# A change to a kernel

A Trainium2 kernel in raw Bass for eight cores. Each change is traced through the code before it is run; then its result is given, and at the end why.

## The inputs

The reference program's inputs, by name, type and shape, before any split over the cores:

~~~text
x: float32 [2, 1024, 256]
cond_1024: float32 [2, 256]
L0_cond_W: float32 [512, 512]
L0_cond_W_b: float32 [512]
L0_cond_U: float32 [512, 256]
L0_cond_U_b: float32 [256]
L0_attn_Wq: float32 [1024, 128]
L0_attn_Wk: float32 [256, 128]
L0_attn_Wv: float32 [256, 128]
L0_attn_Wo: float32 [256, 1024]
L0_attn_q_phase_angle: float32 [16]
L0_attn_alibi_log_slopes: float32 [16]
L0_cond2_W1: float32 [256, 256]
L0_cond2_b1: float32 [256]
L0_cond2_W2: float32 [256, 256]
L0_cond2_b2: float32 [256]
L0_ffn_Wg: float32 [8, 256]
L0_ffn_bg: float32 [8]
L0_ffn_W1: float32 [8, 64, 256]
L0_ffn_W2: float32 [8, 256, 64]
~~~

## The kernel

This version passes the check below. Parts that the changes do not touch are left out, as marked.

~~~python
from contextlib import ExitStack
import concourse.bass as bass
import numpy as np
from concourse import mybir
F32 = mybir.dt.float32
F16 = mybir.dt.float16
U32 = mybir.dt.uint32
I32 = mybir.dt.int32
ACT = mybir.ActivationFunctionType
ALU = mybir.AluOpType
AX = mybir.AxisListType
P = 128
B, T, D = 2, 1024, 256
CORES = 8
STRIPES = CORES // B
ROWS = T // STRIPES
KT = D // P
G3 = 3 * D
GT = G3 // P
WSCALE = 64.0
STEPS = 16
CHUNKS = T // STEPS
QUAD = 4
# ... lines 24 to 30 stand in the diff
REP = HEADS // GROUPS
INNER = HEADS * HD
IC = INNER // P
NB = T // P
KEY_CHUNKS = P // STEPS
QW = P // STRIPES
HALF_T = T // 2
SCORE_SCALE = HD ** -0.5
POS_SCALE = 16.0
PEAK_SCALE = 32.0
MASKED, MASK_STEP = -60000.0, 32.0
RING = 4
LAG = 3
ROUND = 1.5 * 2.0 ** 23
TURN = (6.28125, 0.0019340515136718750, 2 * np.pi - 6.28125 - 0.0019340515136718750)
PI_BELOW = 3.1415925
EXPERTS, RANK = 8, 64
ER = EXPERTS * RANK
MT = ER // P
QB = ROWS // P
FFN_SCALE = 2.0
TOK, POS = 0, 1
class Kept:
    pass
class Programs:
    def __init__(self, sync, pool, act, dve, pe):
        self.sync, self.pool, self.act, self.dve, self.pe = sync, pool, act, dve, pe
def build(nc, ins, out):
    with ExitStack() as ctx:
        def sb(name, shape, dt=F32):
            return ctx.enter_context(nc.sbuf_tensor(name, shape, dt))
        kept = Kept()
        kept.ident = sb("ident", [P, P])
        kept.ident16, kept.ident_less = sb("ident16", [P, P], F16), sb("ident_less", [P, P], F16)
        kept.big_ident, kept.ident_by_key = sb("big_ident", [P, P], F16), sb("ident_by_key", [P, P], F16)
        kept.hist_hi, kept.hist_lo = (sb(name, [P, KT, NB, STEPS, KEY_CHUNKS], F16) for name in ("hist_hi", "hist_lo"))
        kept.stripe_is = sb("stripe_is", [P, STRIPES])
        kept.x_rows = sb("x_rows", [P, KT, ROWS])
        kept.wq_hi, kept.wq_lo = sb("wq_hi", [P, INNER], F16), sb("wq_lo", [P, INNER], F16)
        kept.wkv_hi, kept.wkv_lo = sb("wkv_hi", [P, 2, GROUPS * HD], F16), sb("wkv_lo", [P, 2, GROUPS * HD], F16)
        kept.woT_hi, kept.woT_lo = sb("woT_hi", [P, IC, D], F16), sb("woT_lo", [P, IC, D], F16)
        kept.w1_hi, kept.w1_lo = sb("w1_hi", [P, KT, ER], F16), sb("w1_lo", [P, KT, ER], F16)
        kept.wg_hi, kept.wg_lo = sb("wg_hi", [P, KT, EXPERTS], F16), sb("wg_lo", [P, KT, EXPERTS], F16)
        kept.w2T_hi, kept.w2T_lo = sb("w2T_hi", [P, MT, D], F16), sb("w2T_lo", [P, MT, D], F16)
        kept.bg_wide = sb("bg_wide", [P, EXPERTS])
        kept.gate = sb("gate", [P, KT])
        kept.spread = sb("spread", [64, ER], F16)
        kept.expert_no = sb("expert_no", [P, EXPERTS])
        kept.mask_q = sb("mask_q", [P, P], F16)
        kept.mask_k = sb("mask_k", [P, QW], F16)
        kept.wo_raw, kept.w1_raw, kept.w2_raw = sb("wo_raw", [P, IC, D]), sb("w1_raw", [P, KT, ER]), sb("w2_raw", [P, MT, D])
        kept.wg_raw = sb("wg_raw", [P, KT, EXPERTS])
        kept.select = sb("select", [P, STRIPES, P], F16)
        kept.q_a = sb("q_a", [P, GROUPS, NB, REP, QW], F16)
        kept.k_a = sb("k_a", [P, GROUPS, T], F16)
        kept.v_hi, kept.v_lo = sb("v_hi", [P, NB, GROUPS, 2 * HD], F16), sb("v_lo", [P, NB, GROUPS, 2 * HD], F16)
        with ExitStack() as phase:
            recurrence = gru_phase(nc, phase, ctx, ins, kept)
        with ExitStack() as phase:
            attention = attention_phase(nc, phase, ctx, out, kept)
        loaded = ctx.enter_context(nc.semaphore("loaded"))
        block = ctx.enter_context(nc.Block())
        @block.sync
        def _(sp):
            recurrence.sync(sp)
            sp.sem_inc(loaded, 1)
            attention.sync(sp)
        @block.gpsimd
        def _(pool):
            recurrence.pool(pool)
            pool.wait_ge(loaded, 1)
            attention.pool(pool)
        @block.scalar
        def _(act):
            recurrence.act(act)
            act.wait_ge(loaded, 1)
            attention.act(act)
        @block.vector
        def _(dve):
            recurrence.dve(dve)
# ... lines 111 to 117 left out
def gru_phase(nc, ctx, sems, ins, kept):
# ... lines 119 to 328 left out
        for to, name in ((ident_in_time, "big_ident"), (mask_q_in_time, "mask_q")):
            sp.dma_start(to[:, :], ins[name]).then_inc(keys_in, 16)
        for to, name in ((kept.big_ident, "big_ident"), (kept.mask_k, "mask_k"), (kept.spread, "spread")):
# ... lines 332 to 620 left out
    def run_dve(dve):
# ... lines 622 to 879 left out
        def compare_off():
            ratio = (SMALL / (AGREE * UP)) ** 2
# ... lines 882 to 926 left out
        def compare():
# ... lines 928 to 933 left out
            V.tensor_scalar(apart[:, :], worst[:, :], AGREE ** 2, None, ALU.is_gt).then_inc(counted, 1)
# ... lines 935 to 1267 left out
def attention_phase(nc, ctx, sems, out, kept):
# ... lines 1269 to 1306 left out
    mine_sums, mine_set = sem("mine_sums"), sem("mine_set")
    late_split = sem("late_split")
    LATE_PARTS = 1 + IC + 2 * KT + MT
    side_sums, side_hi, side_lo, side_copied = sem("side_sums"), sem("side_hi"), sem("side_lo"), sem("side_copied")
# ... lines 1311 to 1398 left out
    def run_act(act):
        A = nc.scalar.activation
        A(table_out[:, :], ident[:, 0:1], ACT.Exp)
        def side_high(j):
            kind, n, c = sides[j]
            bank = banks[SIDE_BANK[j]]
            act.wait_ge(side_sums, j + 1)
# ... lines 1406 to 1474 left out
    def run_dve(dve):
        V = nc.vector
        V.memset(weight_split16[:, :, :], 0.0)
        dve.wait_ge(mine_sums, 1)
# ... lines 1479 to 1568 left out
        V.scalar_tensor_tensor(out=logits[:, :, :], in0=l_bank[:, 0:QB * EXPERTS].rearrange("p (q e) -> p q e", q=QB), scalar=1 / WSCALE,
                               in1=kept.bg_wide[:, :].rearrange("p (a e) -> p a e", a=1).broadcast_to((P, QB, EXPERTS)),
                               op0=ALU.mult, op1=ALU.add).then_inc(router, 1)
        dve.wait_ge(router, 1)
        for q in range(QB):
            last = V.max(top[:, q, :], logits[:, q, :])
        last.then_inc(router, 1)
        dve.wait_ge(router, 2)
        V.tensor_tensor(margin[:, :], top[:, :, 0], top[:, :, 1], ALU.subtract).then_inc(margin_set, 1)
        for q in range(QB):
            last = V.max_index(top_no[:, q, :], top[:, q, :], logits[:, q, :])
        last.then_inc(router, 1)
        dve.wait_ge(router, 3)
        V.tensor_copy(top_no32[:, :, :], top_no[:, :, 0:2]).then_inc(router, 1)
        dve.wait_ge(router, 4)
        for q in range(QB):
            for n, to in enumerate((first, second)):
                last = V.tensor_scalar(to[:, q, :], kept.expert_no[:, :], top_no32[:, q, n:n + 1], FFN_SCALE / 2, ALU.is_equal, ALU.mult)
        last.then_inc(router, 1)
        dve.wait_ge(router, 5)
        V.tensor_tensor(lead[:, :, :], first[:, :, :], second[:, :, :], ALU.subtract).then_inc(router, 1)
        V.tensor_tensor(either[:, :, :], first[:, :, :], second[:, :, :], ALU.add).then_inc(router, 1)
        dve.wait_ge(router, 7)
        dve.wait_ge(tanh_set, 1)
        for to, done in ((weight_split16[:, :, 0:EXPERTS], weight_hi_set), (weight, weight_hi_set)):
            for q in range(QB):
                last = V.scalar_tensor_tensor(out=to[:, q, :], in0=lead[:, q, :], scalar=tanh[:, q:q + 1], in1=either[:, q, :],
                                              op0=ALU.mult, op1=ALU.add)
            last.then_inc(done, 1)
        dve.wait_ge(weight_hi_set, 2)
        V.tensor_tensor(weight_split16[:, :, LOW_ROW:LOW_ROW + EXPERTS], weight[:, :, :], weight_split16[:, :, 0:EXPERTS], ALU.subtract
                        ).then_inc(weight_split, 1)
        for q in range(QB):
            dve.wait_ge(h_set, q + 1)
            dve.wait_ge(weight_sums, q + 1)
            V.tensor_tensor(mixed[:, q, :, :], by_tile(w_bank[q], MT), hidden[:, q, :, :], ALU.mult).then_inc(mixed_set, 1)
        for q in range(QB):
            dve.wait_ge(mixed_hi_set, q + 1)
            V.tensor_tensor(mixed_lo[:, q, :, :], mixed[:, q, :, :], mixed_hi[:, q, :, :], ALU.subtract).then_inc(mixed_split, 1)
        for q in range(QB):
            at = slice(P * q, P * (q + 1))
            dve.wait_ge(out_sums, q + 1)
            V.scalar_tensor_tensor(out=outT[:, :, at], in0=by_tile(out_bank[q], KT), scalar=1 / WSCALE, in1=x1T[:, :, at],
                                   op0=ALU.mult, op1=ALU.add).then_inc(out_set, 1)
    def side_products(pe, j):
        MM = nc.tensor.matmul
        kind, n, c = sides[j]
        bank = banks[SIDE_BANK[j]]
        blocks = slice(HALF_NB * c, HALF_NB * (c + 1))
        if j >= AHEAD:
            pe.wait_ge(side_lo, parts_before[bank_before(j) + 1])
            if SIDE_AT_TILE[j] >= PER_GROUP:
                pe.wait_ge(att_set, 8)
        if kind == "k":
            cols = slice(P * n, P * (n + 1))
            for i, (w, h) in enumerate(((kept.wkv_hi, hist_hi), (kept.wkv_lo, hist_hi), (kept.wkv_hi, hist_lo))):
                mm = MM(bank[:, :], w[:, 0, cols], h[:, POS, blocks, :, :].rearrange("p b l j -> p (b l j)"), start=i == 0, stop=i == 2)
        elif kind == "q":
            pe.wait_ge(mine_set, 2)
            for pair in range(2):
                cols = slice(REP * HD * n + P * pair, REP * HD * n + P * (pair + 1))
                for i, (w, h) in enumerate(((kept.wq_hi, mine_hi), (kept.wq_lo, mine_hi), (kept.wq_hi, mine_lo))):
                    mm = MM(bank[:, :].rearrange("p (b a i) -> p a b i", a=2, b=NB)[:, pair, :, :], w[:, cols], h[:, :], start=(pair == 0 and i == 0), stop=True,
                            skip_group_check=True)
        else:
            for a in range(2):
                for i, (h, w) in enumerate(((hist_hi, kept.wkv_hi), (hist_hi, kept.wkv_lo), (hist_lo, kept.wkv_hi))):
                    mm = MM(bank[:, GROUPS * HD * a:GROUPS * HD * (a + 1)], h[:, TOK, 2 * n + a, :, :].rearrange("p l j -> p (l j)"), w[:, 1, :], start=(a == 0 and i == 0), stop=True,
                            skip_group_check=True)
        mm.then_inc(side_sums, 1)
    def own_queries(pe):
        for h, hist in enumerate((hist_hi, hist_lo)):
            for s in range(STRIPES):
                mm = nc.tensor.matmul(mine_bank[:, ROWS * h:ROWS * (h + 1)].rearrange("p (b j a) -> p b a j", b=NB, j=KEY_CHUNKS), kept.select[:, s, :],
                                      hist[:, POS, :, s::STRIPES, :], start=(h == 0 and s == 0), stop=True,
                                      skip_group_check=True)
        mm.then_inc(mine_sums, 1)
    def first_keys(pe):
        side_products(pe, 0)
    def first_products(pe):
        own_queries(pe)
        first_keys(pe)
    def forget_products(pe):
        pe.sem_inc(mine_sums, -1)
        pe.sem_inc(side_sums, -1)
    kept.own_queries, kept.first_keys, kept.first_products, kept.forget_products = own_queries, first_keys, first_products, forget_products
    def run_pe(pe):
        MM, turn = nc.tensor.matmul, nc.tensor.transpose
        def side(j):
            side_products(pe, j)
        def bank_of(turn_no):
            if turn_no >= 2:
                kind, i = turns[turn_no - 2]
                pe.wait_ge(*((peak_done, i + 1) if kind == "max" else (row_set, i + 1)))
            return m_bank[turn_no % 2]
        def maximum(i):
            g, qb, c = maxima[i]
            if i % PER_MAX in (0, HALF_NB):
                pe.wait_ge(side_hi, parts_before[needs(g, qb // HALF_NB) + 1])
            dst, width = bank_of(turns.index(("max", i))), max_width(i)
            masked = c == qb // HALF_NB
            mm = MM(dst[:, 0:width], q_a[0:67, g, qb, :, :].rearrange("p h i -> p (h i)"), k_a[0:67, g, HALF_T * c:HALF_T * c + width],
                    start=True, stop=True, skip_group_check=True)
            if masked:
                mm = MM(dst[:, width - P:width], big_ident[:, :], kept.mask_q[:, :], start=False, stop=True, skip_group_check=True)
            mm.then_inc(peak_sums, 1)
        def row(i):
            g, half = divmod(i, 2)
            pe.wait_ge(peak_set, i + 1)
            dst = bank_of(turns.index(("row", i)))
            for b in range(HALF_NB):
                qb = HALF_NB * half + b
                mm = MM(dst[0:1, P * b:P * (b + 1)], peak16[:, g, qb:qb + 1], ident16[:, :],
                        start=b == 0, stop=True, skip_group_check=True)
            mm.then_inc(row_turned, 1)
        def score(t):
            g, half, kb = tiles[t]
            if kb == 0:
                pe.wait_ge(row_set, 2 * g + half + 1)
            if kb == 0:
                pe.wait_ge(side_copied, copies_before[needs(g, half) + 1])
            if t >= 2:
                pe.wait_ge(probs_set, t - 1)
            dst = tile_view(s_bank[t % 2], t)
            keys, queries = slice(P * kb, P * (kb + 1)), slice(HALF_NB * half + first_block(t), HALF_NB * (half + 1))
            masked = kb >= HALF_NB * half
            MM(dst, k_a[0:97, g, keys], q_a[0:97, g, queries, :, :].rearrange("p b h i -> p (b h i)"), start=True, stop=False)
            mm = MM(dst, k_b[:, g, keys], q_b[:, g, queries, :, :].rearrange("p b h i -> p (b h i)"), start=False, stop=True)
            if masked:
                mm = MM(dst[:, 0:P], ident_by_key[:, :], kept.mask_k[:, :].rearrange("p (a q) -> p a q", a=1).broadcast_to((P, REP, QW)),
                        start=False, stop=True, skip_group_check=True)
            mm.then_inc(scores, 1)
        def use(t):
            g, half, kb = tiles[t]
            r = t % RING
            if t % PER_GROUP == 0 and g >= 2:
                pe.wait_ge(att_set, 8 * (g - 1))
            if g == 0 and kb % 2 == 0:
                pe.wait_ge(side_lo, parts_before[sides.index(("v", max(kb // 2, half), 0)) + 1])
            if kb == 0 and g:
                pe.wait_ge(side_lo, parts_before[max(j for j, i in enumerate(SIDE_BANK) if i == 4 + 2 * (g % 2) + half and SIDE_AT_TILE.get(j, 0) <= t) + 1])
            pe.wait_ge(probs_split, t + 1)
            dst = o_bank[g % 2][half][:, P * first_block(t):]
            for i, (p, v) in enumerate(((probs_hi, v_hi), (probs_hi, v_lo), (probs_lo, v_hi))):
                mm = MM(dst, v[:, kb, g, :], tile_view(p[r], t), start=(kb == 0 and i == 0), stop=True, skip_group_check=True)
            mm.then_inc(probs_used, 1)
        def outputs(g, q):
            at = slice(P * q, P * (q + 1))
            pe.wait_ge(*((att_split, 2 * g + q + 1) if g < GROUPS - 1 else (last_split, q + 1)))
            for m in range(KT):
                for c in (2 * g, 2 * g + 1):
                    for i, (w, a) in enumerate(((kept.woT_hi, att_hi), (kept.woT_lo, att_hi), (kept.woT_hi, att_lo))):
                        mm = MM(by_tile(y_bank[q], KT)[:, m, :], w[:, c, P * m:P * (m + 1)], a[:, c, at],
                                start=(g == 0 and m == 0 and c == 0 and i == 0), stop=True, skip_group_check=True)
            if g == GROUPS - 1:
                mm.then_inc(y_sums, 1)
        def mixture(q):
            at = slice(P * q, P * (q + 1))
            pe.wait_ge(f_split, q + 1)
            for k in range(KT):
                for n, (f, w) in enumerate(((f_hi, kept.wg_hi), (f_hi, kept.wg_lo), (f_lo, kept.wg_hi))):
                    mm = MM(l_bank[:, EXPERTS * q:EXPERTS * (q + 1)], f[:, k, at], w[:, k, :], start=(q == 0 and k == 0 and n == 0), stop=True,
                            skip_group_check=True)
            if q == QB - 1:
                mm.then_inc(logit_sums, 1)
            for m in range(MT):
# ... lines 1735 to 1850 left out
~~~

## The check

Each version is built for the chip and then run in the instruction-level simulator with its race detector on. The run must end, and the outputs must be finite and agree with the reference within bounds. A version can fail by a data race, a semaphore race, a deadlock, NaN or inf, wrong values, a read of memory that it has not written, or a refusal by the build. The simulator fills memory that was never written with NaN and refuses most reads of bytes that still belong to an earlier tile.

## Change 1, to the kernel above

~~~diff
--- before.py
+++ after.py
@@ -24,7 +24,7 @@
 HALVES = 2
 FINE, FINE_CHUNKS = STEPS // HALVES, HALVES * CHUNKS
 PASSES = 3
-AGREE = 2.0 ** -16
+AGREE = 2.0 ** -21
 SMALL = 1.5 * 2.0 ** -6
 UP = 1024.0
 HEADS, GROUPS, HD = 16, 4, 64
@@ -1649,6 +1649,8 @@
         own_queries(pe)
         first_keys(pe)
     def forget_products(pe):
+        pe.wait_ge(mine_sums, 1)
+        pe.wait_ge(side_sums, 1)
         pe.sem_inc(mine_sums, -1)
         pe.sem_inc(side_sums, -1)
     kept.own_queries, kept.first_keys, kept.first_products, kept.forget_products = own_queries, first_keys, first_products, forget_products
~~~

### Trace

1. The diff has two hunks.
 - Hunk 1: `AGREE` goes from 2^-16 to 2^-21. Printed readers are `ratio` in `compare_off` and the immediate `AGREE ** 2` in `compare`. No shape, bank or tag depends on it in the printed lines.
 - Hunk 2: `forget_products` gains two PE waits, on `mine_sums` and `side_sums`, ahead of the two `sem_inc(..., -1)` lines. It allocates nothing.

2. The constants after hunk 1. `AGREE ** 2` is 2^-42, about 2.3e-13, a normal fp32 immediate. In `compare_off`, `AGREE * UP` is 2^-11 and `SMALL` is 1.5 * 2^-6, so `ratio` is (1.5 * 2^5)^2 = 2304, where it was 2.25. Both are finite and nothing is divided by zero. `V.tensor_scalar(apart..., ALU.is_gt)` keeps its operands, so the build sees an ordinary instruction.

3. What the smaller threshold does. `worst > 2^-42` is true more often than `worst > 2^-32`, so `apart` is set more often. The name `forget_products` and its decrements suggest that a disagreement discards speculative first products and repeats work. The branch itself lies in lines left out. Could a tighter test give worse values? A stricter acceptance can only reject results that the old test took. The repeat's own accuracy is not printed, so no failure follows from the visible lines.

4. Can the new waits be met? `first_products` calls `own_queries`, which ends in `mm.then_inc(mine_sums, 1)`, then `first_keys`, i.e. `side_products(pe, 0)`, which ends in `mm.then_inc(side_sums, 1)`. For j = 0 the lines under `if j >= AHEAD` are skipped if AHEAD is at least 1 (its definition is left out), and kind "k" would wait on nothing else. The "q" kind would wait `mine_set`, 2, which comes after the DVE's `mine_sums` wait. Whether `sides[0]` is a "k" is not printed, but the name `first_keys` says so. With both issued earlier on PE, each semaphore reaches 1 from matmuls already on the same queue, and neither wait depends on another engine.

5. Is the decrement ordered without the waits? The Trainium skill's PSUM page says that sequencer-only instructions wait for earlier ones to be dispatched, not completed, while an increment on a matmul fires on its completion. So `sem_inc(side_sums, -1)` could run while the matmul was in flight, which would take the value below 0. With the wait the order is 0, 1, 0 on every schedule. The wait on `side_sums` therefore closes that gap: it keeps the `side_sums` decrement behind the first key product.

6. Could a consumer see the first value 1 before it is taken back? `run_dve` of attention begins with a memset and then `dve.wait_ge(mine_sums, 1)`, and ACT's `side_high` with `act.wait_ge(side_sums, j + 1)`. Both follow the recurrence programs: ACT runs `recurrence.act(act)` and then waits `loaded`; DVE runs `recurrence.dve(dve)` first. If work is repeated, those engines are still in the recurrence when PE forgets, provided that the repeat makes them depend on PE after it. The ordering lines are left out. The new waits delay the decrement slightly, by one matmul's completion, so the window can only matter if no later PE work gates DVE and ACT.

7. Rewriting the banks on a repeat. `own_queries` opens with `start=(h == 0 and s == 0)`, and `side_products` opens with `start=i == 0`. The start clears the bits of the whole bank, so discarded sums are overwritten rather than added to. MATMULs run in program order, so the second set lands after the first. After it, `mine_sums` and `side_sums` are again 1, and the later thresholds `j + 1` still count correctly.

8. Could `forget_products` run twice, or without products? A second call without an issue would now hang on value 0, where the old code would have tried to take the value below 0. That old state would have broken `mine_sums` for DVE as well, so a design that balances the calls is the only one in which the decrement makes sense. The call sites are left out.

9. Weighing. No operand, space or bank rule is touched. The remaining risks are a repeat path exercised more often than before (C or F), and an unbalanced call (D), each resting on unprinted lines. The riskiest new access is the wait on `side_sums`, closed by `mm.then_inc(side_sums, 1)` on the same queue. The forecast is that the version passes.

Verdict before the run: it passes the check (chance of passing: 69 in 100).

### Result

The version passed the check.

## Why change 1 passed

A near version failed with a semaphore race:

~~~text
SemaphoreRace: PE (I-5161) decrements semaphore 213:att_side_sums from 1 to 0 but is not ordered with PE (I-5146): it can find less than the 1 it removes, which takes it below 0.
~~~

From that version to this one:

~~~diff
--- before.py
+++ after.py
@@ -1650,4 +1650,6 @@
         first_keys(pe)
     def forget_products(pe):
+        pe.wait_ge(mine_sums, 1)
+        pe.wait_ge(side_sums, 1)
         pe.sem_inc(mine_sums, -1)
         pe.sem_inc(side_sums, -1)
~~~

The place most likely to break is the pair of lines `pe.sem_inc(mine_sums, -1)` and `pe.sem_inc(side_sums, -1)`. They take back increments that ride on matmuls: `mm.then_inc(mine_sums, 1)` ends `own_queries` and `mm.then_inc(side_sums, 1)` ends `side_products`. The PSUM page of the Trainium skill gives the rule: an increment on an engine instruction fires when it completes, while a sequencer-only instruction waits only for earlier ones to be dispatched. Sharing the PE queue therefore does not order a decrement behind the matmul's increment.

The added `pe.wait_ge(side_sums, 1)` supplies that order for the `side_sums` decrement, and with both waits each decrement now follows a value of at least 1.

The near version differs only by lacking these two lines. Its message has PE (I-5161) decrement `att_side_sums` from 1 to 0 while "not ordered with PE (I-5146)", so the semaphore could go below 0. I-5146 is likely the last matmul of `side_products(pe, 0)`, and `att_side_sums` likely the `side_sums` of the code. The message names only the `side_sums` decrement. The stricter `AGREE` stays in both versions of that comparison, so it is not what repairs the fault. It does bring the fault out: the kernel above has the same unguarded decrements with `AGREE` at 2^-16 and passed, and the near version is that kernel with only `AGREE` changed. The tighter test likely sends the run down the path that calls `forget_products`; that branch is left out.

On a chip. No chip run of this version is shown, and a pass in the simulator leaves that open.

The trace in hindsight. The forecast was right. Step 5 decided it: it cites the dispatch-versus-completion rule and shows that the wait on `side_sums` orders its decrement; the near version's message confirms the gap for `side_sums`. Recounting steps 2 and 3 gives 2^-42, 2304 against 2.25, and 2^-32 for the old threshold, all as stated. 

Steps 3, 6 and 8 rested on left-out lines: the branch that calls `forget_products`, what gates DVE and ACT, and the balance of the calls. Step 4 guessed from a name that `sides[0]` is a "k". The pass settles, for the path that the simulator ran, that the waits are met and that no reported race remains; a path not taken there was not run.

To carry over. When a decrement or clear is issued on the same queue as the matmul whose completion raises that semaphore, check for a wait that covers that completion, or an explicit drain, between them, because the sequencer orders dispatch and not completion.
